# A change to a kernel

A Trainium2 kernel in raw Bass for eight cores. Each change is traced through the code before it is run; then its result is given, and at the end why.

## The inputs

From the reference program:

~~~python
kernel_name = 'mk_seq_postln_d1_jaxref_1024_5d4c30'
~~~

The reference program's inputs, by name, type and shape, before any split over the cores:

~~~text
L0_attn_hidden_states: float32 [16, 2048, 1024]
L0_attn_ln1_g: float32 [1024]
L0_attn_ln1_b: float32 [1024]
L0_attn_wq: float32 [1024, 1024]
L0_attn_bq: float32 [1024]
L0_attn_wk: float32 [1024, 1024]
L0_attn_bk: float32 [1024]
L0_attn_wv: float32 [1024, 1024]
L0_attn_bv: float32 [1024]
L0_attn_wproj: float32 [1024, 1024]
L0_attn_bproj: float32 [1024]
L0_attn_ln2_g: float32 [1024]
L0_attn_ln2_b: float32 [1024]
L0_attn_w1: float32 [1024, 4096]
L0_attn_b1: float32 [4096]
L0_attn_w2: float32 [4096, 1024]
L0_attn_b2: float32 [1024]
L0_ffn_router_w: float32 [8, 1024]
L0_ffn_Wg: float32 [8, 2816, 1024]
L0_ffn_Wu: float32 [8, 2816, 1024]
L0_ffn_Wd: float32 [8, 1024, 2816]
~~~

## The kernel

This version passes the check below. Parts that the changes do not touch are left out, as marked.

~~~python
import numpy as np
import ml_dtypes
from contextlib import ExitStack
import concourse.bass as bass
import concourse.mybir as mybir
from concourse.bass_utils import run_bass_kernel_spmd
from concourse.bass import IndirectOffsetOnAxis
from concourse.alu_op_type import AluOpType as ALU
F32 = mybir.dt.float32
BF16 = mybir.dt.bfloat16
I32 = mybir.dt.int32
U32 = mybir.dt.uint32
AF = mybir.ActivationFunctionType
AX = mybir.AxisListType
HID = 1024
HD = 64
EPS = 1e-5
E_EXP = 8
I_MOE = 2816
I_FFN = 4096
KB = 1024
TB = 128
SKIP = float(1 << 22)
NW1, NW2 = 11, 4
NWC = NW1 + NW2
def windows_for(S):
    return [(max(0, i - 128), min(S, i + 384)) for i in range(0, S, 256)]
def alpha_table(S):
    wins = windows_for(S)
    nw = len(wins)
    al = np.arange(256, dtype=np.float64) / 255.0
    row = np.zeros(512 * nw, dtype=np.float64)
    for w, (start, end) in enumerate(wins):
        L = end - start
        ov = 0 if w == 0 else 256
        for c in range(L):
            if c < ov:
                val = al[c]
            elif w < nw - 1 and c >= L - 256:
                val = 1.0 - al[c - (L - 256)]
# ... lines 41 to 47 stand in the diff
    NT = S // 128
    NFB = NSEQ * S // 512
    wins = windows_for(S)
    NW = len(wins)
    NTOK = NSEQ * S
    NTA = NTOK // 128
    NBLK = 2 * NTOK // TB + E_EXP - 1
    INFO_ROWS = E_EXP * NTOK + NBLK * TB
    NKB = NTOK // TB
    scale = float(HD) ** (-0.5)
    def din(name, shape, dt):
        return nc.dram_tensor(name, shape, dt, kind="ExternalInput").ap()
    x = din("x", [NSEQ, S, HID], F32)
    y = nc.dram_tensor("y", [NSEQ, S, HID], F32, kind="ExternalOutput").ap()
    wq = din("wq", [HID, HID], F32)
    wk = din("wk", [HID, HID], F32)
    wv = din("wv", [HID, HID], F32)
    wproj = din("wproj", [HID, HID], F32)
    w1 = din("w1", [HID, I_FFN], F32)
    w2 = din("w2", [I_FFN, HID], F32)
    router_t = din("router_t", [HID, E_EXP], F32)
    w_up = din("w_up", [E_EXP * NW1 * 128, 4096], F32)
# ... lines 70 to 78 stand in the diff
    d_b2 = din("c_b2", [128, HID], F32)
    d_bq = din("c_bq", [128, 8], F32)
    d_bk = din("c_bk", [128, 8], F32)
    d_b1 = din("c_b1", [128, 32], F32)
    d_tri = din("c_tri", [128, 128], BF16)
    d_iota = din("c_iota", [128, 320], F32)
# ... lines 85 to 96 left out
    ctx = ExitStack()
    with ctx:
        base = (nc.sbuf_base + 31) // 32 * 32
        def place(name, shape, dtype, offset):
            return nc.alloc_sbuf_tensor_at(name, list(shape), dtype, offset=base + offset)
        def sem(name):
            return ctx.enter_context(nc.semaphore(name))
        PB = 200 * KB
        ident = place("ident", [128, 128], BF16, PB)
        ones = place("ones", [128, 128], BF16, PB + 256)
        c_bq = place("c_bq", [128, 8], F32, PB + 512)
        c_bk = place("c_bk", [128, 8], F32, PB + 544)
        c_b1 = place("c_b1", [128, 32], F32, PB + 576)
        c_rt = place("c_rt", [128, 64], BF16, PB + 704)
        spot = {"at": PB + 960}
        def small(name, width, dtype):
# ... lines 113 to 119 stand in the diff
        lg4 = small("lg4", 32, F32)
        top8 = small("top8", 32, F32)
# ... lines 122 to 144 left out
        half_neg = small("half_neg", 4, F32)
# ... lines 146 to 150 left out
        kbk = small("kbk", 72, F32)
        same = small("same", 72, F32)
# ... lines 153 to 187 stand in the diff
        xn2T = place("xn2T", [128, 8 * 512], BF16, 160 * KB)
        xn2 = [place(f"xn2{b}", [128, HID], BF16, 168 * KB + b * 2 * KB) for b in range(2)]
# ... lines 190 to 201 left out
        outb = [place(f"outb{b}", [128, HID], F32, 164 * KB + b * 4 * KB) for b in range(2)]
        widx = place("widx", [128, NBLK * NWC], I32, 172 * KB)
# ... lines 204 to 244 stand in the diff
        s_pmm = sem("proj_mm")
        s_pev = sem("proj_out")
# ... lines 247 to 280 left out
        s_xg = [sem(f"x_in{b}") for b in range(2)]
# ... lines 282 to 296 left out
        def stage_end(eng, who):
            n = stages["n"].get(who, 0) + 1
# ... lines 299 to 462 stand in the diff
        NCU, NCD = E_EXP * NW1 * 2, E_EXP * NW2 * 11 // 4
# ... lines 464 to 565 stand in the diff
            for tt in range(NT):
                b, n = tt % 2, s * NT + tt
                sp.wait_ge(s_pev, 2 * n + 2)
                sp.dma_start(out=base_hbm[128 * n:128 * n + 128, :], in_=base_t[b][:]).then_inc(s_pst[b], 16)
                sp.dma_start(out=o_hbm[128 * n:128 * n + 128, :], in_=o_bf[b][:]).then_inc(s_pst[b], 16)
            for b in range(2):
                sp.wait_ge(s_pst[b], 32 * (s + 1) * NT // 2)
        def act_proj(a, s):
            for tt in range(NT):
                if tt >= 2:
                    a.wait_ge(s_pev, s * 2 * NT + 2 * (tt - 1))
                a.dma_start(out=x0t2[tt % 2][:], in_=x[s, 128 * tt:128 * tt + 128, :]).then_inc(s_xu[tt % 2], 16)
        def dve_proj(v, s):
            v.wait_ge(s_pc, 32 * (s + 1))
            v.tensor_add(c_pb2[:], c_bproj[:], c_b2c[:])
            for tt in range(NT):
                b = tt % 2
                v.wait_ge(s_xu[b], 16 * (s * NT // 2 + tt // 2 + 1))
# ... lines 584 to 586 left out
                for ob in range(2):
                    g = 2 * tt + ob
                    pk = (g + 1) % 2
                    lo, hi = 512 * ob, 512 * ob + 512
                    v.wait_ge(s_pmm, s * 2 * NT + g + 1)
                    if ob == 0 and s * NT + tt >= 2:
                        v.wait_ge(s_pst[b], 32 * (s * NT // 2 + tt // 2))
                    v.drain()
                    v.tensor_tensor(base_t[b][:, lo:hi], psb[pk][:], x0t2[b][:, lo:hi], ALU.add)
                    v.tensor_tensor(o_bf[b][:, lo:hi], psb[pk][:], xbA[b][:, lo:hi], ALU.add).then_inc(s_pev, 1)
        def pe_proj(t, s):
            t.wait_ge(s_wp, 16 * (s + 1))
            for g in range(2 * NT):
                tt, ob, pk = g // 2, g % 2, (g + 1) % 2
                if g >= 2:
                    t.wait_ge(s_pev, s * 2 * NT + g - 1)
# ... lines 603 to 607 left out
        def sp_ffn(sp):
            def o_rows(k):
                for ti in range(4):
                    n = 4 * k + ti
                    if k:
                        sp.wait_ge(s_xn, n - 3)
                    sp.dma_start(out=o_in[ti][:], in_=o_hbm[128 * n:128 * n + 128, :]).then_inc(s_oin[ti], 16)
            def base_rows(n):
                if n >= 3:
                    sp.wait_ge(s_rst[n % 3], 16 * (n // 3))
                    sp.wait_ge(s_x1b, n - 2)
# ... lines 619 to 872 left out
        def pool_ffn(g, bc_info):
# ... lines 874 to 880 left out
            def rstd2(k):
                g.wait_ge(s_var2, k + 1)
                g.tensor_tensor(rs2[:], var2[:], half_neg[:], ALU.pow).then_inc(s_rs2, 1)
            rstd2(0)
            for k in range(NFB):
# ... lines 886 to 889 left out
                for ti in range(4):
# ... lines 891 to 896 stand in the diff
        def dve_tables(v):
            def grid(t, b, e):
                return t[:, 0:b * e].rearrange("p (b e) -> p b e", b=b)
            blocks = c_iota[:, 48:48 + NBLK]
# ... lines 901 to 935 left out
            wv = grid(widf, NBLK, NWC)
# ... lines 937 to 948 left out
        def pool_moe(g, bc_info, bc_wu, bc_wd, bc_tok):
# ... lines 950 to 953 left out
            def down_in(b, c):
                at = NWC * b + NW1 + c
# ... lines 956 to 969 left out
            def sums_out(b):
                g.wait_ge(s_var, b + 1)
                g.tensor_tensor(rst[b % 2][:], var_e[b % 2][:], half_neg[:, 0:1], ALU.pow).then_inc(s_rstd, 1)
                g.indirect_dma_start(r_hbm, IndirectOffsetOnAxis(info_g[b % 4][:, 1:2], 0), rg[b % 2][:], None,
                                     bounds_check=bc_tok, oob_is_err=False).then_inc(s_rsc, 16)
            def rows_out(b):
                g.wait_ge(s_ob, b + 1)
# ... lines 977 to 983 stand in the diff
            rows_in(0)
# ... lines 985 to 1099 left out
        def dve_moe(v):
# ... lines 1101 to 1106 left out
            for b in range(NBLK):
# ... lines 1108 to 1128 left out
                v.tensor_scalar(var_e[b % 2][:], mv[b % 2][:, 1:2], EPS, None, ALU.add).then_inc(s_var, 1)
# ... lines 1130 to 1172 left out
        def pool_program(g):
# ... lines 1174 to 1177 left out
            for s in range(NSEQ):
                pool_qkv(g, s)
# ... lines 1180 to 1186 stand in the diff
            pool_moe(g, bc_info, bc_wu, bc_wd, bc_tok)
        @block.sync
        def sp_program(sp):
            for s in range(NSEQ):
                sp_qkv(sp, s)
                stage_end(sp, "sp")
                sp_att(sp, s)
                stage_end(sp, "sp")
                sp_proj(sp, s)
                stage_end(sp, "sp")
# ... lines 1197 to 1202 stand in the diff
    t[:, 0:32] = 128 * np.arange(32)[None, :] + p[:, None]
# ... lines 1204 to 1224 left out
def _prep_inputs(kw, shard_x, w_up, w_dn):
    bf = ml_dtypes.bfloat16
    rep = lambda a: np.ascontiguousarray(
        np.broadcast_to(np.asarray(a, np.float32), (128, a.shape[-1])))
    S = shard_x.shape[1]
    m = {
# ... lines 1231 to 1236 left out
        "w2": np.ascontiguousarray(kw["L0_attn_w2"], np.float32),
        "router_t": np.ascontiguousarray(kw["L0_ffn_router_w"].T, np.float32),
        "w_up": w_up,
        "w_dn": w_dn,
# ... lines 1241 to 1248 stand in the diff
        "c_bproj": rep(kw["L0_attn_bproj"]),
        "c_b2": rep(kw["L0_attn_b2"]),
        "c_bq": np.ascontiguousarray(
            np.asarray(kw["L0_attn_bq"], np.float32).reshape(8, 128).T),
# ... lines 1253 to 1260 left out
def kernel(**kw):
    x_full = np.asarray(kw["L0_attn_hidden_states"], np.float32)
    B, S, _ = x_full.shape
# ... lines 1264 to 1270 left out
~~~

## The check

Each version is built for the chip and then run in the instruction-level simulator with its race detector on. The run must end, and the outputs must be finite and agree with the reference within bounds. A version can fail by a data race, a semaphore race, a deadlock, NaN or inf, wrong values, a read of memory that it has not written, or a refusal by the build. The simulator fills memory that was never written with NaN and refuses most reads of bytes that still belong to an earlier tile.

## Change 1, to the kernel above

~~~diff
--- before.py
+++ after.py
@@ -41,7 +41,8 @@
             else:
                 val = 1.0
             row[512 * w + c] = val
-    out = np.broadcast_to(row.astype(np.float32), (128, 512 * nw))
+    row = np.concatenate([row[0:1024], row[512 * (nw - 1):]])
+    out = np.broadcast_to(row.astype(np.float32), (128, 1536))
     return np.ascontiguousarray(out.astype(ml_dtypes.bfloat16))
 def build_program(S=2048, NSEQ=2):
     nc = bass.Bass("TRN2", target_bir_lowering=False)
@@ -70,9 +71,9 @@
     w_dn = din("w_dn", [E_EXP * NW2 * 128, 5632], F32)
     d_ident = din("c_ident", [128, 128], BF16)
     d_ones = din("c_ones", [128, 128], BF16)
-    d_alpha = din("c_alpha", [128, 512 * NW], BF16)
-    d_ln1g = din("c_ln1g", [128, HID], F32)
-    d_ln1b = din("c_ln1b", [128, HID], F32)
+    d_alpha = din("c_alpha", [128, 1536], BF16)
+    d_sel = din("c_sel", [128, 32 * 128], BF16)
+    d_ln1 = din("c_ln1", [128, 16], F32)
     d_ln2 = din("c_ln2", [128, 16], F32)
     d_bv = din("c_bv", [128, HID], F32)
     d_bproj = din("c_bproj", [128, HID], F32)
@@ -113,7 +114,13 @@
             at = spot["at"]
             spot["at"] = at + (width * (2 if dtype is BF16 else 4) + 31) // 32 * 32
             return place(name, [128, width], dtype, at)
-        statb = small("statb", 80, F32)
+        c_ln1 = small("c_ln1", 16, F32)
+        mx = small("mx", 48, F32)
+        nm = [small(f"nm{b}", 128, BF16) for b in range(2)]
+        bst1 = small("bst1", 12, F32)
+        mv1 = [small(f"mv1{b}", 2, F32) for b in range(2)]
+        var1 = [small(f"var1{b}", 1, F32) for b in range(2)]
+        rs1 = [small(f"rs1{b}", 1, F32) for b in range(2)]
         c_tri = small("c_tri", 128, BF16)
         c_iota = small("c_iota", 320, F32)
         c_ln2 = small("c_ln2", 16, F32)
@@ -153,35 +160,32 @@
         wbs = small("wbs", 72, F32)
         wbd = small("wbd", 72, F32)
         vidx = small("vidx", 72, I32)
-        W0, W1, W3, W4, W5 = 0, 32 * KB, 96 * KB, 128 * KB, 160 * KB
-        xnT = place("xnT", [128, 8 * S], BF16, W0)
+        W1 = 32 * KB
+        xnT = place("xnT", [128, 8 * S], BF16, 0)
+        ctxT = place("ctx", [128, 8 * S], BF16, 0)
         qT = place("qT", [128, 8 * S], BF16, W1)
         kT = place("kT", [128, 8 * S], BF16, W1 + 32 * KB)
-        v_tm = place("v_tm", [128, NT * 1024], BF16, W3)
-        skipt = place("skipt", [128, INFO_ROWS * 4 // 128], I32, W4)
-        x0t = [place(f"x0t{b}", [128, HID], F32, W5 + b * 4 * KB) for b in range(4)]
-        xn_tmp = [place(f"xnt{b}", [128, HID], BF16, W5 + 16 * KB + b * 2 * KB) for b in range(2)]
-        sq_scr = place("sq", [128, HID], F32, W5 + 20 * KB)
-        c_ln1g = place("ln1g", [128, HID], F32, W5 + 24 * KB)
-        c_ln1b = place("ln1b", [128, HID], F32, W5 + 28 * KB)
-        c_bv = place("bv", [128, HID], F32, W5 + 32 * KB)
-        wbuf = [place(f"wbuf{b}", [128, 8 * 1024], BF16, W4 + b * 16 * KB) for b in range(2)]
-        ctxT = place("ctx", [128, 8 * S], BF16, W0)
-        expE = place("expE", [128, 2048], BF16, W4)
-        expO = place("expO", [128, 2048], BF16, W4 + 4 * KB)
-        wrow = place("wrow", [128, 512], BF16, W4 + 8 * KB)
-        wb_sb = place("wbsb", [128, 512], F32, W4 + 9 * KB)
-        tmp256 = place("tmp256", [128, 256], BF16, W4 + 11 * KB)
-        c_alpha = place("alpha", [128, 512 * NW], BF16, W4 + 12 * KB)
-        lnr = place("lnr", [128, 512], F32, W4 + 20 * KB)
+        v_aug = place("v_aug", [128, NT * 1536], BF16, 96 * KB)
+        wbuf = [place(f"wbuf{b}", [128, 8 * 1024], BF16, 144 * KB + b * 16 * KB) for b in range(2)]
+        skipt = place("skipt", [128, INFO_ROWS * 4 // 128], I32, 144 * KB)
+        x0t = [place(f"x0t{b}", [128, HID], F32, 176 * KB + b * 4 * KB) for b in range(3)]
+        xn1 = [place(f"xn1{b}", [128, HID], BF16, 188 * KB + b * 2 * KB) for b in range(2)]
+        c_bv = place("bv", [128, HID], F32, 192 * KB)
+        mT = place("mT", [128, S], BF16, 196 * KB)
+        ex = [[place(f"ex{b}{kt}", [128, 1024], BF16, (144 + 8 * b + 2 * kt) * KB) for kt in range(4)]
+              for b in range(2)]
+        c_sel = place("sel_row", [128, 32 * 128], BF16, 160 * KB)
+        c_alpha = place("alpha", [128, 1536], BF16, 168 * KB)
+        tmp256 = [place(f"tmp{b}", [128, 256], BF16, 171 * KB + b * 512) for b in range(2)]
+        rec = [place(f"rec{b}", [128, 512], F32, 172 * KB + b * 2 * KB) for b in range(2)]
+        wbufP = place("wbufP", [128, 8 * 1024], BF16, 176 * KB)
         base_t = [place(f"base{b}", [128, HID], F32, W1 + b * 4 * KB) for b in range(2)]
         o_bf = [place(f"obf{b}", [128, HID], BF16, W1 + 8 * KB + b * 2 * KB) for b in range(2)]
-        wbufP = place("wbufP", [128, 8 * 1024], BF16, W4)
-        x0t2 = [place(f"x0u{b}", [128, HID], F32, W5 + b * 4 * KB) for b in range(2)]
-        c_bproj = place("bproj", [128, HID], F32, W5 + 8 * KB)
-        c_b2c = place("b2c", [128, HID], F32, W5 + 12 * KB)
-        c_pb2 = place("pb2", [128, HID], F32, W5 + 16 * KB)
-        xbA = [place(f"xbA{b}", [128, HID], F32, W5 + 20 * KB + b * 4 * KB) for b in range(2)]
+        x0t2 = [place(f"x0u{b}", [128, HID], F32, W1 + 12 * KB + b * 4 * KB) for b in range(2)]
+        c_bproj = place("bproj", [128, HID], F32, W1 + 20 * KB)
+        c_b2c = place("b2c", [128, HID], F32, W1 + 24 * KB)
+        c_pb2 = place("pb2", [128, HID], F32, W1 + 28 * KB)
+        xbA = [place(f"xbA{b}", [128, HID], F32, W1 + 32 * KB + b * 4 * KB) for b in range(2)]
         w1s = place("w1s", [128, 8 * I_FFN], BF16, 0)
         w2s = place("w2s", [128, 32 * HID], BF16, 64 * KB)
         h1T = place("h1T", [128, 32 * 512], BF16, 128 * KB)
@@ -204,41 +208,39 @@
         widf = place("widf", [128, NBLK * NWC], F32, 177 * KB)
         cmp = place("cmp", [128, 640], F32, 182 * KB)
         cmpb = place("cmpb", [128, 640], F32, 185 * KB)
-        psb = [ctx.enter_context(nc.psum_tensor(f"pb{i}", [128, 512], F32)) for i in range(7)]
-        pbT = ctx.enter_context(nc.psum_tensor("pbT", [128, 1024], BF16))
-        pbX = [psb[6][:].bitcast(BF16), pbT[:]]
-        pbTv = pbT[:].rearrange("p (j t) -> p j t", j=8)
+        pp = [ctx.enter_context(nc.psum_tensor(f"pp{i}", [128, 1024], F32)) for i in range(4)]
+        psb = [pp[i // 2][:, 512 * (i % 2):512 * (i % 2) + 512] for i in range(8)]
+        pbT = psb[7].bitcast(BF16)
+        pbX = [psb[6].bitcast(BF16), pbT]
+        pbL = psb[3].bitcast(BF16)
         s_stage = sem("stage_end")
         s_const = sem("const_in")
         s_zero = sem("skip_set")
         s_zst = sem("skip_stored")
         s_cv = [sem(f"converted{i}") for i in range(4)]
         s_rt = sem("router_w_in")
-        s_lnc = sem("ln_const_in")
-        s_lnsum = sem("ln_sum")
-        s_lnsq = sem("ln_sq")
-        s_lnm = sem("ln_mean")
-        s_lnmm = sem("ln_mean_sq")
-        s_lnv = sem("ln_var")
-        s_lnr = sem("ln_rstd")
-        s_x0 = [sem(f"x0_in{b}") for b in range(4)]
-        s_x0u = sem("x0_normed")
-        s_tmp = sem("tm_ready")
-        s_tr = sem("transposed")
-        s_trc = sem("transpose_out")
+        s_bv = sem("bv_in")
+        s_x0 = [sem(f"x0_in{b}") for b in range(3)]
+        s_var1 = sem("ln1_var")
+        s_rs1 = sem("ln1_rstd")
+        s_xn1 = sem("ln1_normed")
+        s_t0 = sem("ln1_transposed")
+        s_e0 = sem("ln1_transpose_out")
         s_w = [sem(f"w_in{b}") for b in range(2)]
         s_qkmm = sem("qkv_mm")
         s_qkev = sem("qk_out")
         s_vev = sem("v_out")
-        s_alpha = sem("alpha_in")
+        s_mxm = sem("row_scores_mm")
+        s_mxr = sem("row_max")
+        s_nm = sem("row_max_tile")
+        s_mtr = sem("row_max_transposed")
+        s_mte = sem("row_max_out")
+        s_ac = sem("att_const_in")
         s_sc = sem("score_mm")
         s_ex = sem("exp_out")
-        s_den = sem("den_mm")
-        s_ln = sem("den_ln")
-        s_wr = sem("wrow_exp")
-        s_wa = sem("wrow_alpha")
-        s_wb = sem("wb_mm")
-        s_ctx = sem("ctx_out")
+        s_av = sem("value_mm")
+        s_wr = sem("den_inverse")
+        s_ctx = sem("ctx_read")
         s_wp = sem("wproj_in")
         s_pc = sem("proj_const_in")
         s_xu = [sem(f"xu_in{b}") for b in range(2)]
@@ -299,164 +301,244 @@
             stages["n"][who] = n
             eng.drain().then_inc(s_stage, 1)
             eng.wait_ge(s_stage, 5 * n)
-        lns = {"pe": 0, "act": 0, "dve": 0}
-        def dve_ln_sum(v, k, col, ap):
-            v.tensor_reduce(statb[:, col:col + 1], ap, AX.X, ALU.add)
-        def act_ln_sq(a, col, ap, scr):
-            a.activation(scr[:], ap, AF.Square, accum_out=statb[:, 16 + col:17 + col]).then_inc(s_lnsq, 1)
-        def dve_ln_finish(v, n, k, sq_total):
-            v.drain()
-            v.tensor_scalar_mul(statb[:, 32:32 + n], statb[:, 0:n], 1.0 / HID).then_inc(s_lnm, 1)
-            v.wait_ge(s_lnsq, sq_total)
-            v.tensor_scalar(statb[:, 48:48 + n], statb[:, 16:16 + n], 1.0 / HID, EPS, ALU.mult, ALU.add)
-            v.wait_ge(s_lnmm, k)
-            v.drain()
-            v.tensor_sub(statb[:, 48:48 + n], statb[:, 48:48 + n], statb[:, 64:64 + n]).then_inc(s_lnv, 1)
-            v.wait_ge(s_lnr, k)
-        def act_ln_finish(a, n, k):
-            a.wait_ge(s_lnm, k)
-            a.activation(statb[:, 64:64 + n], statb[:, 32:32 + n], AF.Square).then_inc(s_lnmm, 1)
-            a.wait_ge(s_lnv, k)
-            a.drain()
-            a.activation(statb[:, 64:64 + n], statb[:, 48:48 + n], AF.Ln)
-            a.drain()
-            a.activation(statb[:, 48:48 + n], statb[:, 64:64 + n], AF.Exp, scale=-0.5).then_inc(s_lnr, 1)
-        def mean(col):
-            return statb[:, 32 + col:33 + col]
-        def rstd(col):
-            return statb[:, 48 + col:49 + col]
-        LN_SEQ = 1
-        SQ_SEQ = NT
-        TR_SEQ = NT
-        def pe_transpose(t, src, n):
-            if n > 1:
-                t.wait_ge(s_trc, n - 1)
-            for j in range(8):
-                i = t.transpose(pbT[:, 128 * j:128 * j + 128], src[:, 128 * j:128 * j + 128], ident[:])
-            i.then_inc(s_tr, 1)
-        def dve_transpose_out(v, dst, cols, tt, n):
-            v.wait_ge(s_tr, n)
-            v.tensor_copy(dst[:].rearrange("p (j t) -> p j t", j=8)[:, :, cols * tt:cols * tt + cols],
-                          pbTv).then_inc(s_trc, 1)
+        def key_block(j):
+            return max(0, 256 * j - 128), min(S, 256 * j + 128)
+        NKV = S // 256 + 1
+        NF = 16 * NT
+        def x_in(n):
+            return s_x0[n % 3], 16 * (n // 3 + 1)
+        def fills(G):
+            if G < 32:
+                return (0, 0) if G < 16 else (G - 16, G - 15)
+            return min(NF, 16 + 4 * (G - 32)), min(NF, 20 + 4 * (G - 32))
         def sp_qkv(sp, s):
             if s == 0:
                 for dst, src in ((ident, d_ident), (ones, d_ones), (c_bq, d_bq), (c_bk, d_bk),
-                                 (c_b1, d_b1), (c_tri, d_tri), (c_iota, d_iota), (c_ln2, d_ln2)):
+                                 (c_b1, d_b1), (c_tri, d_tri), (c_iota, d_iota), (c_ln2, d_ln2), (c_ln1, d_ln1)):
                     sp.dma_start(out=dst[:], in_=src).then_inc(s_const, 16)
-            for dst, src in ((c_ln1g, d_ln1g), (c_ln1b, d_ln1b), (c_bv, d_bv)):
-                sp.dma_start(out=dst[:], in_=src).then_inc(s_lnc, 16)
-            for i in range(2 * NT):
-                b = i % 4
-                if i >= 4:
-                    j = i - 4
-                    if j < NT:
-                        sp.wait_ge(s_lnsum, s * NT + j + 1)
-                        sp.wait_ge(s_lnsq, s * SQ_SEQ + j + 1)
-                    else:
-                        sp.wait_ge(s_x0u, s * NT + j - NT + 1)
-                tt = i % NT
-                sp.dma_start(out=x0t[b][:], in_=x[s, 128 * tt:128 * tt + 128, :]).then_inc(s_x0[b], 16)
-        def x0_wait(eng, s, i):
-            eng.wait_ge(s_x0[i % 4], 16 * (s * NT // 2 + i // 4 + 1))
+            for tt in range(NT):
+                n = s * NT + tt
+                if n >= 3:
+                    sp.wait_ge(s_xn1, n - 2)
+                sp.dma_start(out=x0t[n % 3][:], in_=x[s, 128 * tt:128 * tt + 128, :]).then_inc(s_x0[n % 3], 16)
+                if tt == 3:
+                    sp.dma_start(out=c_bv[:], in_=d_bv).then_inc(s_bv, 16)
+            sp.wait_ge(s_qkmm, s * 96 + 64)
+            sp.dma_start(out=c_sel[:], in_=d_sel).then_inc(s_ac, 16)
+            sp.dma_start(out=c_alpha[:], in_=d_alpha).then_inc(s_ac, 16)
         def dve_qkv(v, s):
+            def stats(tt):
+                n = s * NT + tt
+                b = n % 2
+                v.wait_ge(*x_in(n))
+                for h in range(2):
+                    v.bn_stats(bst1[:, 6 * h:6 * h + 6], x0t[n % 3][:, 512 * h:512 * h + 512])
+                v.drain()
+                v.bn_aggr(mv1[b][:], bst1[:])
+                v.drain()
+                v.tensor_scalar(var1[b][:], mv1[b][:, 1:2], EPS, None, ALU.add).then_inc(s_var1, 1)
+            def norm(tt):
+                n = s * NT + tt
+                b = n % 2
+                v.wait_ge(s_rs1, n + 1)
+                if n >= 2:
+                    v.wait_ge(s_t0, n - 1)
+                v.tensor_scalar(xn1[b][:], x0t[n % 3][:], mv1[b][:, 0:1], rs1[b][:],
+                                ALU.subtract, ALU.mult).then_inc(s_xn1, 1)
+            def row_max(f):
+                t, h = f // 16, f % 16
+                j = (t + 1) // 2
+                v.wait_ge(s_mxm, s * NF + f + 1)
+                if 2 <= j <= NKV - 3:
+                    v.tensor_reduce(mx[:, 3 * h:3 * h + 3], pp[2 + f % 2][:, 0:768].rearrange("p (b k) -> p b k", b=3),
+                                    AX.X, ALU.max).then_inc(s_mxr, 1)
+                    return
+                for part in range(0 if j else 1, 3 if j < NKV - 1 else 2):
+                    lo, hi = (e - (256 * j - 384) for e in key_block(j - 1 + part))
+                    i = v.tensor_reduce(mx[:, 3 * h + part:3 * h + part + 1], pp[2 + f % 2][:, lo:hi], AX.X, ALU.max)
+                i.then_inc(s_mxr, 1)
+            def row_max_tile(t):
+                n, j = s * NT + t, (t + 1) // 2
+                parts = mx[:].rearrange("p (h b) -> p h b", b=3)
+                dst = nm[n % 2][:].rearrange("p (r a h) -> p r a h", r=2, a=4)
+                if n >= 2:
+                    v.wait_ge(s_mtr, n - 1)
+                v.drain()
+                for part in range(0 if j else 1, 2 if j < NKV - 1 else 1):
+                    i = v.tensor_tensor(dst[:, :, (j - 1 + part) % 2, :],
+                                        parts[:, :, part].unsqueeze(1).broadcast_to([128, 2, 16]),
+                                        parts[:, :, part + 1].unsqueeze(1).broadcast_to([128, 2, 16]), ALU.max)
+                i.then_inc(s_nm, 1)
+                v.drain()
+            def v_out(g):
+                tt, ob = g // 2, g % 2
+                dst = v_aug[:, 1536 * tt + 768 * ob:1536 * tt + 768 * ob + 768]
+                v.wait_ge(s_qkmm, s * 96 + 64 + g + 1)
+                v.tensor_tensor(dst.rearrange("p (h a d) -> p h a d", h=4, a=3)[:, :, 0:3:2, :],
+                                psb[(64 + g) % 3].rearrange("p (h a d) -> p h a d", h=4, a=2),
+                                c_bv[:, 512 * ob:512 * ob + 512].rearrange("p (h a d) -> p h a d", h=4, a=2),
+                                ALU.add).then_inc(s_vev, 1)
             if s == 0:
                 v.memset(half_neg[:], -0.5)
                 v.memset(skipt[:], int(SKIP)).then_inc(s_zero, 1)
-            for tt in range(NT):
-                x0_wait(v, s, tt)
-                v.tensor_reduce(statb[:, tt:tt + 1], x0t[tt % 4][:], AX.X, ALU.add).then_inc(s_lnsum, 1)
-            dve_ln_finish(v, NT, s * LN_SEQ + 1, s * SQ_SEQ + NT)
-            v.wait_ge(s_lnc, 48 * (s + 1))
-            for tt in range(NT):
-                x0_wait(v, s, NT + tt)
-                v.drain()
-                v.tensor_scalar(sq_scr[:], x0t[tt % 4][:], mean(tt), rstd(tt),
-                                ALU.subtract, ALU.mult).then_inc(s_x0u, 1)
-                v.drain()
-                v.tensor_tensor(sq_scr[:], sq_scr[:], c_ln1g[:], ALU.mult)
-                if tt >= 2:
-                    v.wait_ge(s_tr, s * TR_SEQ + tt - 1)
-                v.drain()
-                v.tensor_tensor(xn_tmp[tt % 2][:], sq_scr[:], c_ln1b[:], ALU.add).then_inc(s_tmp, 1)
-                dve_transpose_out(v, xnT, 128, tt, s * TR_SEQ + tt + 1)
-            for g in range(2 * NT):
-                tt, ob, pk = g // 2, g % 2, (64 + g + 1) % 4
-                v.wait_ge(s_qkmm, s * 96 + 64 + g + 1)
-                v.tensor_tensor(v_tm[:, 1024 * tt + 512 * ob:1024 * tt + 512 * ob + 512], psb[pk][:],
-                                c_bv[:, 512 * ob:512 * ob + 512], ALU.add).then_inc(s_vev, 1)
+                for b in range(2):
+                    v.memset(nm[b][:], 0.0)
+            stats(0)
+            for tt in range(4):
+                if tt < 3:
+                    stats(tt + 1)
+                norm(tt)
+            v.wait_ge(s_bv, 16 * (s + 1))
+            for G in range(96):
+                tb, i = G // 16, G % 16
+                if tb < 3 and i % 4 == 0:
+                    stats(4 * tb + 4 + i // 4)
+                if tb < 3 and i % 4 == 2:
+                    norm(4 * tb + 4 + i // 4)
+                if G > 64:
+                    v_out(G - 65)
+                for f in range(*fills(G)):
+                    row_max(f)
+                    if f % 16 == 15:
+                        row_max_tile(f // 16)
+            v_out(31)
         def act_qkv(a, s):
+            def ln1_out(tt):
+                n = s * NT + tt
+                a.wait_ge(s_t0, n + 1)
+                for kk in range(8):
+                    lo = S * kk + 128 * tt
+                    i = a.activation(xnT[:, lo:lo + 128], pbL[:, 128 * kk:128 * kk + 128], AF.Identity,
+                                     bias=c_ln1[:, 8 + kk:9 + kk], scale=c_ln1[:, kk:kk + 1])
+                i.then_inc(s_e0, 1)
+            def row_max_out(t):
+                n = s * NT + t
+                a.wait_ge(s_mtr, n + 1)
+                a.activation(mT[:, 128 * t:128 * t + 128], pbL[:, 0:128], AF.Copy).then_inc(s_mte, 1)
             if s == 0:
                 a.wait_ge(s_zero, 1)
                 a.dma_start(out=info_hbm.rearrange("(p n) f -> p (n f)", p=128), in_=skipt[:]).then_inc(s_zst, 16)
-            for tt in range(NT):
-                x0_wait(a, s, tt)
-                a.drain()
-                act_ln_sq(a, tt, x0t[tt % 4][:], sq_scr)
-            act_ln_finish(a, NT, s * LN_SEQ + 1)
-            if s == 0:
-                a.wait_ge(s_const, 16 * 8)
-            for g in range(64):
-                dst, bias = (qT, c_bq) if g < 32 else (kT, c_bk)
-                j, tb, pk = (g % 32) // 4, g % 4, (g + 1) % 4
-                a.wait_ge(s_qkmm, s * 96 + g + 1)
-                a.activation(dst[:, S * j + 512 * tb:S * j + 512 * tb + 512], psb[pk][:], AF.Identity,
-                             bias=bias[:, j:j + 1]).then_inc(s_qkev, 1)
+                a.wait_ge(s_const, 16 * 9)
+            for tt in range(4):
+                ln1_out(tt)
+            for G in range(96):
+                tb, i = G // 16, G % 16
+                if G < 64:
+                    dst, bias = (qT, c_bq) if i < 8 else (kT, c_bk)
+                    j = i % 8
+                    a.wait_ge(s_qkmm, s * 96 + G + 1)
+                    a.activation(dst[:, S * j + 512 * tb:S * j + 512 * tb + 512], psb[G % 3], AF.Identity,
+                                 bias=bias[:, j:j + 1]).then_inc(s_qkev, 1)
+                if tb < 3 and i % 4 == 3:
+                    ln1_out(4 * tb + 4 + i // 4)
+                if G >= 34 and G % 4 == 2 and (G - 34) // 4 < NT - 1:
+                    row_max_out((G - 34) // 4)
+            row_max_out(NT - 1)
         def pool_qkv(g, s):
             if s == 0:
                 g.dma_start(out=c_rt[:].rearrange("p (kk e) -> p kk e", kk=8),
                             in_=router_t.rearrange("(kk p) e -> p kk e", p=128)).then_inc(s_rt, 16)
                 g.wait_ge(s_zst, 16)
-            for b, src in ((0, wq), (1, wk), (0, wv)):
-                if src is wv:
-                    g.wait_ge(s_qkmm, s * 96 + 32)
+            def w_in(b, src):
                 g.dma_start(out=wbuf[b][:].rearrange("p (kk o) -> p kk o", kk=8),
                             in_=src.rearrange("(kk p) o -> p kk o", p=128)).then_inc(s_w[b], 16)
+            w_in(0, wq)
+            w_in(1, wk)
+            c = s * (NCQ + NCA)
+            for tt in range(NT):
+                n = s * NT + tt
+                g.wait_ge(s_var1, n + 1)
+                g.tensor_tensor(rs1[n % 2][:], var1[n % 2][:], half_neg[:, 0:1], ALU.pow).then_inc(s_rs1, 1)
+                if s == 0 and tt == 3:
+                    g.memset(v_aug[:].rearrange("p (h a d) -> p h a d", a=3, d=64)[:, :, 1, :], 1.0)
+                if tt >= 4:
+                    for i in range(3):
+                        convert(g, c + 3 * (tt - 4) + i)
+            g.wait_ge(s_qkmm, s * 96 + 56)
+            w_in(0, wv)
+            for i in range(3 * (NT - 4), NCQ):
+                convert(g, c + i)
         def pe_qkv(t, s):
+            def ln1_rows(tt):
+                n = s * NT + tt
+                t.wait_ge(s_xn1, n + 1)
+                if n:
+                    t.wait_ge(s_e0, n)
+                if s * NT + max(0, tt - 11):
+                    t.wait_ge(s_mte, s * NT + max(0, tt - 11))
+                for j in range(8):
+                    i = t.transpose(pbL[:, 128 * j:128 * j + 128], xn1[n % 2][:, 128 * j:128 * j + 128], ident[:])
+                i.then_inc(s_t0, 1)
+            def row_scores(f):
+                tt, h = f // 16, f % 16
+                j, r, c0, dst = (tt + 1) // 2, 64 * (h % 2), S * (h // 2), pp[2 + f % 2]
+                n = s * NF + f
+                if n >= 2:
+                    t.wait_ge(s_mxr, n - 1)
+                first, at = max(0, 256 * j - 384), 256 * j - 384
+                mid, last = min(S, 256 * j + 128), min(S, 256 * j + 384)
+                i = t.matmul(dst[:, first - at:mid - at], qT[r:r + 64, c0 + 128 * tt:c0 + 128 * tt + 128],
+                             kT[r:r + 64, c0 + first:c0 + mid], start=True, stop=True)
+                if j < NKV - 1:
+                    i = t.matmul(dst[:, 512:512 + last - mid], qT[r:r + 64, c0 + 128 * tt:c0 + 128 * tt + 128],
+                                 kT[r:r + 64, c0 + mid:c0 + last], start=True, stop=True)
+                i.then_inc(s_mxm, 1)
+            def row_max_rows(tt):
+                n = s * NT + tt
+                t.wait_ge(s_nm, n + 1)
+                t.wait_ge(s_e0, s * NT + min(NT, tt + 12))
+                if n:
+                    t.wait_ge(s_mte, n)
+                t.transpose(pbL[:, 0:128], nm[n % 2][:], ident[:]).then_inc(s_mtr, 1)
             if s == 0:
-                t.wait_ge(s_const, 16 * 8)
-            for tt in range(NT):
-                t.wait_ge(s_tmp, s * NT + tt + 1)
-                pe_transpose(t, xn_tmp[tt % 2], s * TR_SEQ + tt + 1)
-            t.wait_ge(s_trc, s * TR_SEQ + NT)
-            for g in range(96):
-                pk = (g + 1) % 4
-                if g == 0:
+                t.wait_ge(s_const, 16 * 9)
+            for tt in range(4):
+                ln1_rows(tt)
+            for G in range(96):
+                tb, i, pk = G // 16, G % 16, G % 3
+                if i == 0 and tb < 4:
+                    t.wait_ge(s_e0, s * NT + 4 * tb + 4)
+                if G == 0:
                     t.wait_ge(s_w[0], 16 * (2 * s + 1))
-                if g == 32:
+                if G == 8:
                     t.wait_ge(s_w[1], 16 * (s + 1))
-                if g == 64:
+                if G == 64:
                     t.wait_ge(s_w[0], 16 * (2 * s + 2))
-                if g >= 68:
-                    t.wait_ge(s_vev, s * 32 + g - 67)
-                elif g >= 4:
-                    t.wait_ge(s_qkev, s * 64 + g - 3)
+                if G >= 67:
+                    t.wait_ge(s_vev, s * 32 + G - 66)
+                elif G >= 3:
+                    t.wait_ge(s_qkev, s * 64 + G - 2)
+                f, fend = fills(G)
+                if f < fend and G % 16 == 0:
+                    t.wait_ge(s_qkev, s * 64 + min(64, G))
                 for kk in range(8):
-                    if g < 64:
-                        j, tb, wb = (g % 32) // 4, g % 4, wbuf[g // 32]
-                        i = t.matmul(psb[pk][:], wb[:, 1024 * kk + 128 * j:1024 * kk + 128 * j + 128],
+                    if G < 64:
+                        wb, j = wbuf[i // 8], i % 8
+                        m = t.matmul(psb[pk], wb[:, 1024 * kk + 128 * j:1024 * kk + 128 * j + 128],
                                      xnT[:, S * kk + 512 * tb:S * kk + 512 * tb + 512],
                                      start=(kk == 0), stop=(kk == 7))
                     else:
-                        tt, ob = (g - 64) // 2, g % 2
-                        i = t.matmul(psb[pk][:], xnT[:, S * kk + 128 * tt:S * kk + 128 * tt + 128],
+                        tt, ob = (G - 64) // 2, G % 2
+                        m = t.matmul(psb[pk], xnT[:, S * kk + 128 * tt:S * kk + 128 * tt + 128],
                                      wbuf[0][:, 1024 * kk + 512 * ob:1024 * kk + 512 * ob + 512],
                                      start=(kk == 0), stop=(kk == 7))
-                i.then_inc(s_qkmm, 1)
+                    if kk == 7:
+                        m.then_inc(s_qkmm, 1)
+                    if kk % 2 and f < fend:
+                        if f >= 16 and f % 16 == 8:
+                            row_max_rows(f // 16 - 1)
+                        row_scores(f)
+                        f += 1
+                if tb < 3 and i % 4 == 3:
+                    ln1_rows(4 * tb + 4 + i // 4)
+            row_max_rows(NT - 1)
         units = [(w, hp) for w in range(NW) for hp in range(8)]
         NU = len(units)
         ktiles = [(end - start) // 128 for start, end in wins]
-        exps_by = np.concatenate([[0], np.cumsum([2 * ktiles[w] for w, hp in units])]).astype(int).tolist()
-        def bank_free(s, u, kt):
-            n = ktiles[units[u][0]]
-            if kt >= 2:
-                return s * exps_by[-1] + exps_by[u] + 2 * (kt - 1)
-            if u == 0:
-                return 0
-            m = ktiles[units[u - 1][0]]
-            last = m - 1 if (m - 1) % 2 == kt % 2 else m - 2
-            return s * exps_by[-1] + exps_by[u - 1] + 2 * (last + 1)
+        tiles_to = np.concatenate([[0], np.cumsum([ktiles[w] for w, hp in units])]).astype(int).tolist()
+        NS = tiles_to[-1]
         def sp_att(sp, s):
-            sp.dma_start(out=c_alpha[:], in_=d_alpha).then_inc(s_alpha, 16)
+            pass
         w_up2, wub2 = (w.rearrange("r (a c) -> (r a) c", c=2048) for w in (w_up, wub_hbm))
         w_dn2, wdb2 = (w.rearrange("r (a c) -> (r a) c", c=512) for w in (w_dn, wdb_hbm))
         w_dn2, wdb2 = (w.rearrange("(q a) c -> q (a c)", a=4) for w in (w_dn2, wdb2))
@@ -464,102 +546,118 @@
         w12 = [(w1b_hbm.rearrange("r (a c) -> (r a) c", c=2048), w1.rearrange("r (a c) -> (r a) c", c=2048)),
                (w2b_hbm.rearrange("(q a) c -> q (a c)", a=2), w2.rearrange("(q a) c -> q (a c)", a=2))]
         NCF = 32
-        NCV = (NCF + NCU + NCD) // NSEQ
+        NCV = NCF + NCU + NCD
+        NCF3 = 3
+        NCQ = 46
+        NCA = (NCV - NCF3 * NTA) // NSEQ - NCQ
+        def convert(g, i):
+            if i >= 4:
+                g.wait_ge(s_cv[i % 4], 16 * (i // 4))
+            if i < NCF:
+                (dst, src), r = w12[i // 16], 128 * (i % 16)
+            elif i < NCF + NCU:
+                dst, src, r = wub2, w_up2, 128 * (i - NCF)
+            else:
+                dst, src, r = wdb2, w_dn2, 128 * (i - NCF - NCU)
+            g.dma_start(out=dst[r:r + 128, :], in_=src[r:r + 128, :]).then_inc(s_cv[i % 4], 16)
         def pool_att(g, s):
-            for i in range(s * NCV, (s + 1) * NCV):
-                if i >= 4:
-                    g.wait_ge(s_cv[i % 4], 16 * (i // 4))
-                if i < NCF:
-                    (dst, src), r = w12[i // 16], 128 * (i % 16)
-                elif i < NCF + NCU:
-                    dst, src, r = wub2, w_up2, 128 * (i - NCF)
+            g.dma_start(out=wbufP[:].rearrange("p (kk o) -> p kk o", kk=8),
+                        in_=wproj.rearrange("(kk p) o -> p kk o", p=128)).then_inc(s_wp, 16)
+            for i in range(NCA):
+                convert(g, s * (NCQ + NCA) + NCQ + i)
+        def pe_att(t, s):
+            def scores(u, kt):
+                w, hp = units[u]
+                start, end = wins[w]
+                L, c0, n = end - start, S * hp + start, s * NS + tiles_to[u] + kt
+                dst = pp[n % 2]
+                if n >= 2:
+                    t.wait_ge(s_ex, n - 1)
+                for r in range(2):
+                    k = 128 * (16 * (w % 2) + 2 * hp + r)
+                    t.matmul(dst[:, 512 * r:512 * r + L], c_sel[64 * r:64 * r + 64, k:k + 128],
+                             mT[64 * r:64 * r + 64, start:end], start=True, stop=False)
+                for r in range(2):
+                    i = t.matmul(dst[:, 512 * r:512 * r + L], kT[64 * r:64 * r + 64, c0 + 128 * kt:c0 + 128 * kt + 128],
+                                 qT[64 * r:64 * r + 64, c0:c0 + L], start=False, stop=True)
+                i.then_inc(s_sc, 1)
+            def values(u, kt):
+                w, hp = units[u]
+                start, end = wins[w]
+                L, n = end - start, s * NU + u
+                if kt == 0 and n >= 2:
+                    t.wait_ge(s_ctx, n - 1)
+                t.wait_ge(s_ex, s * NS + tiles_to[u] + kt + 1)
+                for r in range(2):
+                    at = 1536 * (start // 128 + kt) + 192 * hp + 64 * r
+                    i = t.matmul(pp[2 + n % 2][:, 512 * r:512 * r + L], v_aug[:, at:at + 128],
+                                 ex[n % 2][kt][:, 512 * r:512 * r + L], start=(kt == 0), stop=(kt == ktiles[w] - 1))
+                if kt == ktiles[w] - 1:
+                    i.then_inc(s_av, 1)
+            t.wait_ge(s_ac, 32 * (s + 1))
+            for u, (w, hp) in enumerate(units):
+                before = ktiles[units[u - 1][0]] if u else 0
+                scores(u, 0)
+                scores(u, 1)
+                for kt in range(min(2, before)):
+                    values(u - 1, kt)
+                for kt in range(2, ktiles[w]):
+                    scores(u, kt)
+                    if kt < before:
+                        values(u - 1, kt)
+                for kt in range(ktiles[w], before):
+                    values(u - 1, kt)
+            for kt in range(ktiles[units[-1][0]]):
+                values(NU - 1, kt)
+        def act_att(a, s):
+            def inverse(u, step):
+                L = wins[units[u][0]][1] - wins[units[u][0]][0]
+                n = s * NU + u
+                b = n % 2
+                if step == 0:
+                    a.wait_ge(s_av, n + 1)
+                    if n >= 2:
+                        a.wait_ge(s_ctx, n - 1)
+                    a.activation(rec[b][0:64, 0:L], pp[2 + b][64:128, 0:L], AF.Ln)
+                    a.activation(rec[b][64:128, 0:L], pp[2 + b][0:64, 512:512 + L], AF.Ln)
                 else:
-                    dst, src, r = wdb2, w_dn2, 128 * (i - NCF - NCU)
-                g.dma_start(out=dst[r:r + 128, :], in_=src[r:r + 128, :]).then_inc(s_cv[i % 4], 16)
-        def pe_att(t, s):
+                    a.drain()
+                    a.activation(rec[b][:, 0:L], rec[b][:, 0:L], AF.Exp, scale=-1.0).then_inc(s_wr, 1)
+            for u, (w, hp) in enumerate(units):
+                L, n = wins[w][1] - wins[w][0], s * NU + u
+                for kt in range(ktiles[w]):
+                    m = s * NS + tiles_to[u] + kt
+                    if kt == 0 and n >= 2:
+                        a.wait_ge(s_av, n - 1)
+                    a.wait_ge(s_sc, m + 1)
+                    a.activation(ex[n % 2][kt][:].rearrange("p (r q) -> p r q", r=2)[:, :, 0:L],
+                                 pp[m % 2][:].rearrange("p (r q) -> p r q", r=2)[:, :, 0:L], AF.Exp,
+                                 scale=scale).then_inc(s_ex, 1)
+                    if u >= 2 and kt < 2:
+                        inverse(u - 2, kt)
+            for u in (NU - 2, NU - 1):
+                inverse(u, 0)
+                inverse(u, 1)
+        def dve_att(v, s):
+            v.wait_ge(s_ac, 32 * (s + 1))
             for u, (w, hp) in enumerate(units):
                 start, end = wins[w]
-                L, nkt, c0 = end - start, ktiles[w], S * hp + start
-                n = s * NU + u
-                for kt in range(nkt):
-                    if u or kt >= 2:
-                        t.wait_ge(s_ex, bank_free(s, u, kt))
-                    t.matmul(psb[kt % 2][:, 0:L], kT[0:64, c0 + 128 * kt:c0 + 128 * kt + 128],
-                             qT[0:64, c0:c0 + L], start=True, stop=True)
-                    t.matmul(psb[2 + kt % 2][:, 0:L], kT[64:128, c0 + 128 * kt:c0 + 128 * kt + 128],
-                             qT[64:128, c0:c0 + L], start=True, stop=True).then_inc(s_sc, 1)
-                if n:
-                    t.wait_ge(s_ctx, n)
-                t.wait_ge(s_ex, s * exps_by[-1] + exps_by[u + 1])
-                for par, ex in ((0, expE), (1, expO)):
-                    for kt in range(nkt):
-                        hcol = 1024 * (start // 128 + kt) + 64 * (2 * hp + par)
-                        t.matmul(psb[4][64 * par:64 * par + 64, 0:L], v_tm[:, hcol:hcol + 64],
-                                 ex[:, 512 * kt:512 * kt + L], start=(kt == 0), stop=(kt == nkt - 1),
-                                 tile_position=(0, 64 * par))
-                if n:
-                    t.wait_ge(s_ln, n)
-                for par, ex in ((0, expE), (1, expO)):
-                    for kt in range(nkt):
-                        i = t.matmul(psb[5][32 * par:32 * par + 1, 0:L], ones[:, 0:1],
-                                     ex[:, 512 * kt:512 * kt + L], start=(kt == 0), stop=(kt == nkt - 1),
-                                     tile_position=(0, 32 * par))
-                i.then_inc(s_den, 1)
-                t.wait_ge(s_wa, n + 1)
-                for par in range(2):
-                    r = 32 * par
-                    i = t.matmul(psb[6][64 * par:64 * par + 64, 0:L], ones[r:r + 1, 0:64], wrow[r:r + 1, 0:L],
-                                 start=True, stop=True, tile_position=(32 * par, 64 * par))
-                i.then_inc(s_wb, 1)
-        def act_att(a, s):
-            sc = 0
-            for u, (w, hp) in enumerate(units):
-                L, nkt = wins[w][1] - wins[w][0], ktiles[w]
-                n = s * NU + u
-                if n:
-                    a.wait_ge(s_den, n)
-                for kt in range(nkt):
-                    sc += 1
-                    a.wait_ge(s_sc, s * exps_by[-1] // 2 + sc)
-                    a.activation(expE[:, 512 * kt:512 * kt + L], psb[kt % 2][:, 0:L], AF.Exp,
-                                 scale=scale).then_inc(s_ex, 1)
-                    a.activation(expO[:, 512 * kt:512 * kt + L], psb[2 + kt % 2][:, 0:L], AF.Exp,
-                                 scale=scale).then_inc(s_ex, 1)
-                a.wait_ge(s_den, n + 1)
-                for r in (0, 32):
-                    i = a.activation(lnr[r:r + 1, 0:L], psb[5][r:r + 1, 0:L], AF.Ln)
-                i.then_inc(s_ln, 1)
-                if n:
-                    a.wait_ge(s_wb, n)
-                a.drain()
-                for r in (0, 32):
-                    i = a.activation(wrow[r:r + 1, 0:L], lnr[r:r + 1, 0:L], AF.Exp, scale=-1.0)
-                i.then_inc(s_wr, 1)
-        def dve_att(v, s):
-            v.wait_ge(s_alpha, 16 * (s + 1))
-            for u, (w, hp) in enumerate(units):
-                start, end = wins[w]
-                L = end - start
-                ov = 0 if w == 0 else 256
-                n = s * NU + u
+                L, ov, n = end - start, 0 if w == 0 else 256, s * NU + u
+                b, al, cc = n % 2, 512 * (0 if w == 0 else 1 if w < NW - 1 else 2), S * hp + start
                 v.wait_ge(s_wr, n + 1)
-                for r in (0, 32):
-                    i = v.tensor_tensor(wrow[r:r + 1, 0:L], wrow[r:r + 1, 0:L],
-                                        c_alpha[r:r + 1, 512 * w:512 * w + L], ALU.mult)
-                i.then_inc(s_wa, 1)
-                v.wait_ge(s_wb, n + 1)
-                v.tensor_copy(wb_sb[:, 0:L], psb[6][:, 0:L])
-                cc = S * hp + start
-                v.drain()
-                i = v.tensor_tensor(ctxT[:, cc + ov:cc + L], psb[4][:, ov:L], wb_sb[:, ov:L], ALU.mult)
-                if w > 0:
-                    v.tensor_tensor(tmp256[:], psb[4][:, 0:256], wb_sb[:, 0:256], ALU.mult)
+                v.tensor_tensor(rec[b][:, 0:L], rec[b][:, 0:L], c_alpha[:, al:al + L], ALU.mult)
+                v.drain()
+                if w:
+                    for r in (0, 64):
+                        v.tensor_tensor(tmp256[b][r:r + 64, :], pp[2 + b][r:r + 64, 8 * r:8 * r + 256],
+                                        rec[b][r:r + 64, 0:256], ALU.mult)
+                for r in (0, 64):
+                    i = v.tensor_tensor(ctxT[r:r + 64, cc + ov:cc + L], pp[2 + b][r:r + 64, 8 * r + ov:8 * r + L],
+                                        rec[b][r:r + 64, ov:L], ALU.mult)
+                i.then_inc(s_ctx, 1)
+                if w:
                     v.drain()
-                    i = v.tensor_tensor(ctxT[:, cc:cc + 256], ctxT[:, cc:cc + 256], tmp256[:], ALU.add)
-                i.then_inc(s_ctx, 1)
-        def pool_proj(g, s):
-            g.dma_start(out=wbufP[:].rearrange("p (kk o) -> p kk o", kk=8),
-                        in_=wproj.rearrange("(kk p) o -> p kk o", p=128)).then_inc(s_wp, 16)
+                    v.tensor_tensor(ctxT[:, cc:cc + 256], ctxT[:, cc:cc + 256], tmp256[b][:], ALU.add)
         def sp_proj(sp, s):
             sp.dma_start(out=c_bproj[:], in_=d_bproj).then_inc(s_pc, 16)
             sp.dma_start(out=c_b2c[:], in_=d_b2).then_inc(s_pc, 16)
@@ -891,6 +989,8 @@
                     n = 4 * k + ti
                     g.wait_ge(s_var3, n + 1)
                     g.tensor_tensor(rst[n % 2][:], var_e[n % 2][:], half_neg[:, 0:1], ALU.pow).then_inc(s_rs3, 1)
+                    for i in range(NCF3 * n, NCF3 * n + NCF3):
+                        convert(g, NSEQ * (NCQ + NCA) + i)
             scatter(NFB - 1)
             for b in range(2):
                 g.wait_ge(s_scat[b], 16 * 8 * NFB // 2)
@@ -977,7 +1077,7 @@
                 g.indirect_dma_start(y_rows, IndirectOffsetOnAxis(info_g[b % 4][:, 2:3], 0), outb[b % 2][:], None,
                                      bounds_check=bc_tok, oob_is_err=False).then_inc(s_ysc[b % 2], 16)
             for i in range(4):
-                g.wait_ge(s_cv[i], 16 * (2 * NCV // 4))
+                g.wait_ge(s_cv[i], 16 * (NCV // 4))
             g.wait_ge(s_tab, 1)
             info_in(0)
             info_in(1)
@@ -1180,7 +1280,6 @@
                 stage_end(g, "pool")
                 pool_att(g, s)
                 stage_end(g, "pool")
-                pool_proj(g, s)
                 stage_end(g, "pool")
             pool_ffn(g, bc_info)
             stage_end(g, "pool")
@@ -1197,6 +1296,12 @@
             sp_ffn(sp)
             stage_end(sp, "sp")
     return nc
+def sel_table():
+    t = np.zeros((128, 32, 128), np.float32)
+    for k in range(32):
+        t[k, k, :] = -1.0
+        t[64 + k, k, :] = -1.0
+    return np.ascontiguousarray(t.reshape(128, 32 * 128).astype(ml_dtypes.bfloat16))
 def iota_table(ntok):
     t = np.zeros((128, 320), np.float32)
     p = np.arange(128)
@@ -1241,8 +1346,9 @@
         "c_ident": np.eye(128, dtype=np.float32).astype(bf),
         "c_ones": np.ones((128, 128), dtype=np.float32).astype(bf),
         "c_alpha": alpha_table(S),
-        "c_ln1g": rep(kw["L0_attn_ln1_g"]),
-        "c_ln1b": rep(kw["L0_attn_ln1_b"]),
+        "c_sel": sel_table(),
+        "c_ln1": np.ascontiguousarray(np.concatenate(
+            [np.asarray(kw[k], np.float32).reshape(8, 128).T for k in ("L0_attn_ln1_g", "L0_attn_ln1_b")], axis=1)),
         "c_ln2": np.ascontiguousarray(np.concatenate(
             [np.asarray(kw[k], np.float32).reshape(8, 128).T for k in ("L0_attn_ln2_g", "L0_attn_ln2_b")], axis=1)),
         "c_bv": rep(kw["L0_attn_bv"]),
~~~

### Trace

**Step 1. Hunks in order (S=2048, NSEQ=2, NT=16, NW=8).**
- `alpha_table`, `d_alpha`: 1536 columns. New inputs `c_sel`, `c_ln1`.
- `small`: `statb` goes; `c_ln1`, `mx`, `nm`, `bst1`, `mv1`, `var1`, `rs1` come.
- SBUF map: `v_aug` 96–144 KB, `wbuf` 144–176, `ex`, `c_sel`, `rec`, `mT`, `wbufP`; proj buffers move to W1.
- PSUM: four two-bank `pp`; `psb` become slices; `pbL` is bank 3.
- Semaphores: LN1 and attention ones are replaced; row-max ones come.
- qkv on all engines: bn_stats LN1, row-max pass, ones columns in `v_aug`.
- attention: `-max` by a selector matmul, denominators from the ones columns.
- converts: split over qkv, attention and FFN; MoE wait becomes `NCV // 4`.
- `pool_proj` removed; `sel_table` and host inputs added.

**Step 2. SBUF overlaps.** `c_sel` (8 KB) at 160 and `c_alpha` at 168 lie in `wbuf[1]` (160–176). SP waits `s_qkmm` 96s+64, and `wbuf[i // 8]` is read only for G<64, so `wk` is finished. `ex` spans 144–160, `tmp256` 171–172, `rec` 172–176, `wbufP` 176–192 over `x0t`/`xn1`, loaded after a stage end. `mT` is 196–200, ending at PB. `skipt` is 1308 words at 144; Pool waits `s_zst` before `w_in(0, wq)`. Small area: −320 B, +64+192+512+64+192 = +704 net. Other widths there are left out, so the total cannot be formed.

**Step 3. LN1.** Can pool overwrite `rs1[n%2]` early? It waits `s_var1` n+1, and `stats(n)` is issued after `norm(n-2)` in both the prologue (`stats(2)` after `norm(0)`) and the loop, with drains between. `var1` and `mv1` follow the same order. `x0t[n%3]` is reloaded at `s_xn1` ≥ n−2, meaning norm n−3 is done. `xn1[n%2]` waits `s_t0` ≥ n−1. `stats(tt+1)` before `norm(tt)` needs load n+1, gated on norm n−2: no cycle. Gamma and beta are per partition after the transpose, matching `reshape(8, 128).T`. `s_const` gets nine DMAs and the waits say 16*9.

**Step 4. Banks 0–2.** PE at G waits `s_qkev` G−2, so G−3, the same G%3, is out. G=66 needs 64. G=67 needs `s_vev` 1, which is `v_out(0)` reading bank 64%3. DVE issues it at G=65, without needing PE beyond G=65. The last `v_out(31)` follows the loop. `wv` overwrites `wbuf[0]` after count 56; the last `wq` group is G=55.

**Step 5. Bank 3, shared by LN1 transposes and row-max transposes.** `fills`: G=16..31 gives f=0..15, then four per G to f=255 at G=91. `row_max_rows(0)` falls at f=24, G=34, needing `s_e0` 12; tile 11 was at G=31. `ln1_rows(12)` at G=35 needs `s_mte` 1; ACT's `row_max_out(0)` is at G=34. Likewise G=38/39, 42/43, 46/47. `row_max_rows(4)` at G=50 needs 16. At f=248, G=90, is tile 14; ACT's G=90 is `row_max_out(14)`; tile 15 trails on both. Does `s_nm` arrive? Tile 0's `row_max_tile` is at DVE G=31, tile 1's at G=35 before PE's use at G=38. No cycle appears.

**Step 6. Row-max data.** At G=16 PE waits `s_qkev` 16 (tokens <512); tile 0 needs keys <384. G=32..47 does tiles 1–4: tile 4 reaches 896<1024. G=48..63 tiles 5–8: 1408<1536. G=64 waits for all. These waits ask for groups PE has already issued, and ACT's earlier items (for instance `row_max_out(7)` at G=62) are fed by PE at or before that G.

Blocks: t=0 gives j=0, columns 384:512 and 512:768, parts 1 and 2; the tile reads just those. t=15 gives j=8, columns 0:384, parts 0 and 1. Middle j=2..6 reads 768 columns, all written. The two matmuls lie in different banks. `mx` is drained before and after the tile. `nm` is zeroed first; reuse waits `s_mtr` n−1.

**Step 7. Is the selected row the right head?** `nm` column is 64r+16a+h, a = window parity. `sel_table` has −1 at row k of block k, in both halves; `pe_att` picks 16*(w%2)+2hp+r. Tile t lies in windows j−1 and j only, so a stale parity slot is never selected for that tile. The bf16 rounding of the maximum cancels, because numerator and denominator share it.

**Step 8. `v_aug` and denominators.** Per pair: V even, ones, V odd. r=0 puts values on partitions 0–63, sums on 64–127; r=1 the reverse. `Ln` reads `pp[64:128, 0:L]` and `pp[0:64, 512:512+L]` accordingly, and DVE's `8 * r` is 512 for r=64. The Pool memset of ones precedes the tile 4 pow, which `norm(4)` waits for. The proj buffers end at 72 KB, so the ones survive into s=1.

**Step 9. Attention synchronisation.** `scores` waits `s_ex` n−1 for `pp[n%2]`. Each r has its own bank and always the same row tile, as the Trainium skill asks of row tiles on PSUM; `start=True` then `start=False` accumulate in that bank. `ex[n%2]` is rewritten after `s_av` n−1. `values` at kt 0 waits `s_ctx` n−1, whose increment comes after every DVE read of `pp` and `rec`. `rec` is rewritten after the same count, and `a.drain()` separates Ln from Exp. The page on VectorE says its pipeline does not make a same-engine read after write safe; `v.drain()` stands after the alpha multiply and before the overlap add.
Deadlock? `values(u-2,0)` needs ctx of u−4, whose inverse ACT runs in unit u−2 at kt 1, needing `values(u-4)`, issued in PE's unit u−3. At the end `values(NU-1,0)` needs ctx of NU−3, done in ACT's last unit. This closes.
The final add to `ctxT` follows `s_ctx`, yet PE proj reads only after a stage end with a drain.

**Step 10. Alpha and overlap.** Rows 1..6 are equal, so three rows suffice. w=1 writes 384..640 and adds 128..384, already written by w=0.

**Step 11. Converts.** NCV=32+176+88=296; NCA=(296−96)/2−46=54; 2·100+96=296, 74 per semaphore, equal to the MoE wait. FFN's loads of the converted weights are left out; w1 and w2 are indices 0–31, issued in the first qkv.

**Step 12. Proj.** `wbufP` loads in attention, PE waits `s_wp`; pool still calls three stage ends per sequence. `psb[pk][:]` on a slice is ordinary indexing.

**Step 13. Weighing.** No fault is found. The riskiest access is the shared bank 3, closed by the `s_e0` and `s_mte` waits in `ln1_rows` and `row_max_rows`. Residual risk is the small-area space and left-out users of removed names. The forecast is a pass.

Verdict before the run: it passes the check (chance of passing: 80 in 100).

### Result

The version passed the check. It also gave the right result on a Trainium2 chip.

## Why change 1 passed

A near version failed with a data race:

~~~text
PsumBankConflict: PSUM bank conflict (core 0): DVE READ(pp2) and the earlier PE WRITE(pp2) both use PSUM bank 5, partitions 0-31, and nothing orders them: the earlier instruction is PE instruction #419 and engine DVE is only synchronized with PE instructions through #412.
Prior Instruction I-703 :  PE Matmult out=[dt.bfloat16@pp2_set+1536:[[2048, 128], [1, 128]]] in=[dt.bfloat16@ident_43_set:[[128, 128], [1, 128]], dt.bfloat16@nm0_51_set:[[128, 128], [1, 128]]] start_tensor_calc=True stop_tensor_calc=True is_transpose=True tile_size=(128, 128) tile_position=(0, 0)  update:S[row_max_transposed]++1
[cut]
~~~

From that version to this one:

~~~diff
--- before.py
+++ after.py
@@ -214,5 +214,4 @@
         pbX = [psb[6].bitcast(BF16), pbT]
         pbL = psb[3].bitcast(BF16)
-        mb = [pp[2 + b][:, 768:832].bitcast(BF16) for b in range(2)]
         s_stage = sem("stage_end")
         s_const = sem("const_in")
@@ -416,5 +415,5 @@
                 n = s * NT + t
                 a.wait_ge(s_mtr, n + 1)
-                a.activation(mT[:, 128 * t:128 * t + 128], mb[t % 2], AF.Copy).then_inc(s_mte, 1)
+                a.activation(mT[:, 128 * t:128 * t + 128], pbL[:, 0:128], AF.Copy).then_inc(s_mte, 1)
             if s == 0:
                 a.wait_ge(s_zero, 1)
@@ -466,4 +465,6 @@
                 if n:
                     t.wait_ge(s_e0, n)
+                if s * NT + max(0, tt - 11):
+                    t.wait_ge(s_mte, s * NT + max(0, tt - 11))
                 for j in range(8):
                     i = t.transpose(pbL[:, 128 * j:128 * j + 128], xn1[n % 2][:, 128 * j:128 * j + 128], ident[:])
@@ -486,7 +487,8 @@
                 n = s * NT + tt
                 t.wait_ge(s_nm, n + 1)
-                if n >= 2:
-                    t.wait_ge(s_mte, n - 1)
-                t.transpose(mb[tt % 2], nm[n % 2][:], ident[:]).then_inc(s_mtr, 1)
+                t.wait_ge(s_e0, s * NT + min(NT, tt + 12))
+                if n:
+                    t.wait_ge(s_mte, n)
+                t.transpose(pbL[:, 0:128], nm[n % 2][:], ident[:]).then_inc(s_mtr, 1)
             if s == 0:
                 t.wait_ge(s_const, 16 * 9)
~~~

The riskiest spot is where PE puts the 128x128 transpose of `nm`. It needs a bank whose reader PE has waited for.

This version writes `pbL[:, 0:128]`, bank 3, read in this phase only by ACT. In `row_max_rows`, `t.wait_ge(s_e0, s * NT + min(NT, tt + 12))` and `t.wait_ge(s_mte, n)` make ACT finish first. In `ln1_rows` a wait on `s_mte` guards the other direction.

The near version wrote `mb`, columns 768:832 of `pp[2 + b]`. The columns are unused, but for `pp[2]` they lie in bank 5 (for `pp[3]`, in bank 7), whose other half DVE reads as columns 512:768 in `row_max`. Its transpose waited only for `s_nm` and `s_mte`, never for `s_mxr`. The score matmuls do wait, through `t.wait_ge(s_mxr, n - 1)`.

The pair can be recounted. The transpose for tile 0 stands before `row_scores(24)`. After the last matmul of f=22 come two projection matmuls, two for f=23, two projection matmuls, then the transpose: seven instructions, #412 to #419. The DVE read is therefore likely f=22's.

The rule, in message and skill page alike, goes by bank and 32-partition quadrant, not by address. The page has such an overlap raise `PSUM_COLLISION`; the near version on a chip: not run.

The trace in hindsight. The forecast was right. Step 5 decided it: it took bank 3 as shared and ran the `s_e0` and `s_mte` waits through G=34/35, 38/39, 50 and 90, and those are the lines in which the near version differs.



Recounted and holding: 1308 words of `skipt`, 704 bytes net, f=24 at G=34, f=255 at G=91, tile 4 reaching 896, NCA=54, 74 converts per semaphore.

Steps 2, 11 and 13 left the small-area total, FFN's loads of the converted weights and users of removed names to left-out lines; the pass settles these for the check. Step 12's `psb[pk][:]` on a slice was stated without a rule, and the build accepts it.

To carry over. When a PE result is moved into unused columns of a PSUM tile, find every engine that reads or writes any column of that 2 KiB bank in the same quadrants, and check that PE's write is ordered after that engine's earlier accesses and before its later ones, as well as against the reader of the new columns.
